# A change to a kernel

A Trainium2 kernel in Tile. Each change is traced through the code before it is run; then its result is given, and at the end why.

## The inputs

From the reference program:

~~~python
kernel_name = 'mk_seq_preln_d1_jaxref_r8_92c32f'
~~~

The reference program's inputs, by name, type and shape:

~~~text
L0_attn_x: float32 [16, 256, 128]
L0_attn_norm_w: float32 [128]
L0_attn_op_w: float32 [128, 128]
L0_attn_op_b: float32 [128]
L0_attn_f_in_w: float32 [514, 64]
L0_attn_f_conv_w: float32 [384, 4]
L0_attn_f_conv_b: float32 [384]
L0_attn_f_dt_bias: float32 [2]
L0_attn_f_A_log: float32 [2]
L0_attn_f_D: float32 [2]
L0_attn_f_gnorm_w: float32 [128]
L0_attn_f_outp_w: float32 [64, 128]
L0_attn_b_in_w: float32 [514, 64]
L0_attn_b_conv_w: float32 [384, 4]
L0_attn_b_conv_b: float32 [384]
L0_attn_b_dt_bias: float32 [2]
L0_attn_b_A_log: float32 [2]
L0_attn_b_D: float32 [2]
L0_attn_b_gnorm_w: float32 [128]
L0_attn_b_outp_w: float32 [64, 128]
L0_ffn_gate_w: float32 [64, 128]
L0_ffn_gate_bias: float32 [64]
L0_ffn_Wg: float32 [64, 88, 128]
L0_ffn_Wu: float32 [64, 88, 128]
L0_ffn_Wd: float32 [64, 128, 88]
L0_ffn_Sg: float32 [176, 128]
L0_ffn_Su: float32 [176, 128]
L0_ffn_Sd: float32 [128, 176]
~~~

## The kernel

This version passes the check below. Parts that the changes do not touch are left out, as marked.

~~~python
from contextlib import ExitStack
import concourse.bass as bass
import concourse.tile as tile
from concourse import mybir
from concourse.masks import make_identity
from concourse._compat import with_exitstack
F32 = mybir.dt.float32
F32R = mybir.dt.float32r
I32 = mybir.dt.int32
AF = mybir.ActivationFunctionType
ALU = mybir.AluOpType
AX = mybir.AxisListType
PE = mybir.EngineType.PE
SP = mybir.EngineType.SP
ACT = mybir.EngineType.Activation
P = 128
NB = 16
L = 256
H = 128
E = 64
IH = 88
HW = H + E
RW = HW + 1
EPS = 1e-5
SENT = -3.0e38
BIG = 524288.0
NTK = NB * L // 128
TPE = NTK + 1
NT = (8 * NTK + E - 1 + 3) // 4 * 4
NACC = 3
XZ = 2
NTS = 292
GROUPS = (2, 2, 2, 2, 2, 2, 2, 2)
SO = (0, 3, 6)
YO = (0, 3, 6)
OO = (0, 5, 10)
BO = (0, 1, 3)
DO = (0, 0, 0)
LO = (0, 0, 1)
LBB = 3
FS = 6
LLB = 2
NS = 3
PRE = 4
XZB = 8
BCB = 3
XQB = 6
@with_exitstack
def block_kernel(ctx: ExitStack, tc: tile.TileContext, a: dict, out: bass.AP):
    nc = tc.nc
    vec, act, pe, pool, sp = nc.vector, nc.scalar, nc.tensor, nc.gpsimd, nc.sync
    cst = ctx.enter_context(tc.tile_pool(name="cst", bufs=1))
    dr = ctx.enter_context(tc.tile_pool(name="dr", bufs=1, space=bass.MemoryType.DRAM))
    attn = ctx.enter_context(ExitStack())
    pa = attn.enter_context(tc.tile_pool(name="pa", bufs=1, space=bass.MemoryType.PSUM))
    def psa(name):
        k = {"psu": "u", "pst": "u", "psp": "p", "psb": "b", "pss": "s", "psy": "y",
             "pso": "g", "psg": "g", "psw": "s"}[name[:3]]
        return pa.tile([P, 512], F32, tag="ps" + k, name=name, bufs=2 if k == "p" else 1)
    def psm(name):
        return pa.tile([P, 512], F32, tag="psr", name=name)
    def sm(hp, shape, dt, tag, n, name, **kw):
        w = 1
        for x in shape[1:]:
            w *= x
        t = hp.tile([shape[0], w * 2 // n], dt, tag=tag, name=name, **kw)[:, 0:w]
        return t if len(shape) == 2 else t.rearrange("p (a b) -> p a b", b=shape[2])
# ... lines 68 to 86 left out
        act.activation(q, g, AF.Silu, scale=-1.0)
# ... lines 88 to 96 left out
    xp = ctx.enter_context(tc.tile_pool(name="xp", bufs=1))
    xt = {}
    def load_x(b):
        t = xp.tile([P, 2, H], F32, name=f"xt{b}")
        sp.dma_start(t, a["x"][b * L:(b + 1) * L, :].rearrange("(i p) c -> p i c", p=P))
        xt[b] = t
    for b in range(PRE):
        load_x(b)
    def norm1(p2, b0, n):
        nt = 2 * n
        mv = sm(p2, [P, nt, 2], F32, "mv", n, f"mv{b0}")
        for g in range(n):
            for i in range(2):
                st = p2.tile([P, 6], F32, tag="st", name="st", bufs=3)
                vec.bn_stats(st, xt[b0 + g][:, i, :])
                vec.bn_aggr(mv[:, g * 2 + i, :], st)
        ve = sm(p2, [P, 2, nt], F32, "ve", n, "ve")
        vec.tensor_scalar(ve[:, 0, :], mv[:, :, 1], EPS, None, ALU.add)
        vec.tensor_scalar(ve[:, 1, :], mv[:, :, 1], 1.0 + EPS, EPS * EPS, ALU.mult, ALU.add)
        sc = sm(p2, [P, 2, nt], F32, "s12", n, "s12")
        small_rsqrt(p2, sc, ve, [P, 2, nt], "ra", n)
        ms = sm(p2, [P, 2, nt], F32, "ms12", n, "ms12")
        vec.scalar_tensor_tensor(ms, sc, -1.0, mv[:, :, 0].unsqueeze(1).to_broadcast([P, 2, nt]), ALU.mult, ALU.mult)
        vec.tensor_scalar(sc[:, 0, :], sc[:, 0, :], 1.0, None, ALU.add)
        return sc[:, 0, :], sc[:, 1, :], ms[:, 0, :], ms[:, 1, :]
    p0 = ctx.enter_context(tc.tile_pool(name="p0", bufs=2))
    early = norm1(p0, 0, GROUPS[0])
    wgu = cst.tile([P, E, 176], F32, name="wgu")
    used = [0]
    def tmp(rows, *shape):
        n = 1
        for v in shape:
            n *= v
        t = wgu.rearrange("p e i -> p (e i)")[0:rows, used[0]:used[0] + n]
        used[0] += n
        if len(shape) == 1:
            return t
        ax = " ".join("abc"[:len(shape)])
        return t.rearrange(f"p ({ax}) -> p {ax}", **dict(zip("abc", shape)))
    ident = cst.tile([P, P], F32, name="ident")
    make_identity(nc, ident)
    id2 = cst.tile([P, 4, P], F32, name="id2")
# ... lines 139 to 141 left out
    WB, WA, WC = [], [], []
    prm = cst.tile([P, 16], F32, name="prm")
    act.dma_start(prm, a["prm"])
    nw, gn, da_, dd_ = prm[:, 0:2], prm[:, 2:4], prm[:, 8:12], prm[:, 12:16]
    CB = [prm[:, 4 + 2 * d:6 + 2 * d] for d in range(2)]
# ... lines 147 to 160 left out
    onesf = cst.tile([P, P], F32, name="onesf")
    pool.memset(onesf, 1.0)
    onesr = cst.tile([P, P], F32R, name="onesr")
    vec.tensor_copy(onesr, onesf)
    trin = cst.tile([P, P], F32R, name="trin")
# ... lines 166 to 170 left out
    negr = cst.tile([P, P], F32R, name="negr")
    vec.tensor_scalar(negr, onesf, -1.0, None, ALU.mult)
    uinc = cst.tile([E, E], F32, name="uinc")
# ... lines 174 to 176 left out
    iot = cst.tile([E, NT], F32, name="iot")
    pool.iota(iot, pattern=[[1, NT]], base=0, channel_multiplier=0,
              allow_small_or_imprecise_dtypes=True)
    ecol = cst.tile([E, 1], F32, name="ecol")
    pool.iota(ecol, pattern=[[0, 1]], base=0, channel_multiplier=1, allow_small_or_imprecise_dtypes=True)
    e63 = cst.tile([E, 1], F32, name="e63")
    vec.tensor_scalar(e63, ecol, float(E - 1), None, ALU.is_equal)
    erow = cst.tile([1, E], F32, name="erow")
    pool.iota(erow, pattern=[[1, E]], base=0, channel_multiplier=0, allow_small_or_imprecise_dtypes=True)
    crow = cst.tile([1, E], F32R, name="crow")
    vec.tensor_scalar(crow, erow, float(TPE * P), float(P), ALU.mult, ALU.add)
    zero = cst.tile([P, RW], F32, name="zero")
    pool.memset(zero, 0.0)
    pool.iota(zero[:, HW:RW].bitcast(I32), pattern=[[0, 1]], base=0, channel_multiplier=1)
    trow = cst.tile([P, NTK], I32, name="trow")
    pool.iota(trow, pattern=[[P, NTK]], base=P, channel_multiplier=1)
    hr = cst.tile([E, 388], F32R, name="hr")
    vec.tensor_copy(hr, hf)
    vec.tensor_tensor(hr[32:64, :], hf[32:64, :], hr[32:64, :].bitcast(F32), ALU.subtract)
    BR = [hr[:, 0:130], hr[:, 130:260]]
    OB = hr[:, 260:388]
    for d in range(2):
        wi, cw = wi2[:, d, :], cw2[:, d]
        wb = cst.tile([P, 514], F32, name=f"wb{d}")
        wa = cst.tile([P, 384], F32, name=f"wa{d}")
# ... lines 202 to 211 left out
        ps = psa(f"pswc{d}")
        pe.matmul(ps[:, 0:P], ow2[:, d, :], op2[:, d, :], start=True, stop=True)
        wc = cst.tile([P, P], F32, name=f"wc{d}")
        vec.tensor_scalar(wc, ps[:, 0:P], gn[:, d:d + 1], None, ALU.mult)
        WC.append(wc)
    nA = cst.tile([P, 4], F32, name="nA")
# ... lines 218 to 228 left out
    p1 = attn.enter_context(tc.tile_pool(name="p1", bufs=1))
    p2 = attn.enter_context(tc.tile_pool(name="p2", bufs=2))
    SB = [[cst.tile([P, 260], F32, name=f"sb{d}_{k}") for k in range(NS)] for d in range(2)]
# ... lines 232 to 234 left out
    wgate = cst.tile([P, E], F32, name="wgate")
    gbias = cst.tile([P, E], F32, name="gbias")
    wsh = cst.tile([P, 352], F32, name="wsh")
    hT = cst.tile([P, NTK, P], F32, name="hT")
    zac = cst.tile([P, H], F32, name="zac")
    wsd = cst.tile([IH, 2, H], F32, name="wsd")
    wd = cst.tile([IH, E, H], F32, name="wd")
    DA = dr.tile([8 * NB, P], F32, name="da")
    XD = dr.tile([E * TPE + 1, P, RW], F32, name="xd")
    AC = [dr.tile([(NTK + 1) * P, H], F32, name=f"ac{i}") for i in range(NACC)]
    def load_ffn(i, after):
        def hold(t):
            vec.tensor_copy(t, after[0:t.shape[0], :])
        if i == 0:
            sp.dma_start(wgate, a["gatew"])
            sp.dma_start(gbias, a["gateb"].partition_broadcast(P))
        elif i == -1:
            sp.dma_start(XD[E * TPE], zero)
            for q in range(4):
                sp.dma_start(XD[0:E * TPE].rearrange("(e t) p h -> t p e h", t=TPE)[0, :, q * 16:(q + 1) * 16],
                             zero.unsqueeze(1).to_broadcast([P, 16, RW]))
        elif i < 9:
            q = i - 1
            hold(wgu[:, q * 8, 0:1])
            sp.dma_start(wgu[:, q * 8:(q + 1) * 8, :], a["wgu"][:, q * 8:(q + 1) * 8, :])
        elif i < 13:
            q = i - 9
            hold(wd[:, q * 16, 0:1])
            sp.dma_start(wd[:, q * 16:(q + 1) * 16, :], a["wd"][:, q * 16:(q + 1) * 16, :])
        elif i < 13 + NACC:
            q = i - 13
            if q == 0:
                hold(wsh[:, 0:1])
                sp.dma_start(wsh, a["wsh"])
                sp.dma_start(wsd, a["wsd"])
                hold(zac[:, 0:1])
                vec.memset(zac, 0.0)
            sp.dma_start(AC[q][0:P, :], zac)
            for n0 in (0, NTK // 2):
                n1 = n0 + NTK // 2
                sp.dma_start(AC[q][P * (n0 + 1):P * (n1 + 1), :].rearrange("(n p) h -> p n h", p=P),
                             zac.unsqueeze(1).to_broadcast([P, NTK // 2, H]))
    U, T = {}, {}
    def st_norm(b, g, stats):
        s1, s2, ms1, ms2 = stats
        xn = p2.tile([P, 2, 2, 2, 64], F32, tag="xn", name=f"xn{b}", bufs=1)
        for i in range(2):
            c = g * 2 + i
            xi = xt[b][:, i, :].rearrange("p (d c) -> p d c", d=2)
            act.activation(xn[:, i], xi.unsqueeze(2).to_broadcast([P, 2, 2, 64]), AF.Identity,
                           scale=s2[:, c:c + 1], bias=ms2[:, c:c + 1])
            act.activation(xt[b][:, i, :], xt[b][:, i, :], AF.Identity, scale=s1[:, c:c + 1], bias=ms1[:, c:c + 1])
        T[b] = {"xn": xn}
    def st_u(b, d):
        xn = T[b]["xn"]
        S = SB[d][b % NS]
        psu = psa(f"psu{b}{d}")
        for i in range(2):
            pe.transpose(psu[:, i * P:(i + 1) * P], xn[:, i, d].rearrange("p k c -> p (k c)"), ident)
        for k in range(2):
            h0 = 64 * k
            sh = 4 - k
            dst = S[h0:h0 + 64, sh:sh + L]
            s_ = psu[h0:h0 + 64, 0:L]
            if d == 1:
                s_ = s_[:, ::-1]
            act.copy(dst, s_)
        U[b, d] = {"S": S}
    def st_p(b, d, dtr):
        u = U[b, d]
        S = u["S"]
        xz = p2.tile([P, 2, 256], F32, tag="xz", name=f"xz{b}{d}", bufs=XZB)
        for i in range(2):
            psp = psa(f"psp{b}{d}{i}")
            t0 = 3 + i * P
            pe.matmul(psp[:, 0:258], S[:, t0:t0 + P], WB[d][:, 0:258], start=True, stop=False)
            pe.matmul(psp[:, 0:130], onesr[0:64, :], BR[d], start=False, stop=False)
            pe.matmul(psp[:, 2:130], S[:, t0 - 2:t0 - 2 + P], WA[d][:, 0:128], start=False, stop=True)
            act.copy(dtr.rearrange("p (b d h i) -> p b d h i", i=2, d=2, h=2)[:, pos[b], d, :, i], psp[:, 0:2])
            act.activation(xz[:, i, :], psp[:, 2:258], AF.Silu)
        u["xz"] = xz
    def st_bc(b, d):
        u = U[b, d]
        S = u["S"]
        psb = psa(f"psb{b}{d}")
        for k, t in ((0, "bt"), (1, "ct")):
            o = p2.tile([P, L], F32, tag=t, name=f"{t}{b}{d}", bufs=BCB)
            pe.matmul(psb[:, k * L:(k + 1) * L], WB[d][:, 258 + k * 128:386 + k * 128], S[:, 3:3 + L],
                      start=True, stop=False)
            pe.matmul(psb[:, k * L:(k + 1) * L], WA[d][:, 128 + k * 128:256 + k * 128], S[:, 1:1 + L],
                      start=False, stop=True)
            u[t] = o
        for k, t in ((0, "bt"), (1, "ct")):
            act.activation(u[t], psb[:, k * L:(k + 1) * L], AF.Silu, bias=CB[d][:, k:k + 1])
    def st_dt(dtr, n):
        c = 8 * n
        shp = [P, c]
        av = sm(p2, shp, F32, "av", n, "av")
        vec.scalar_tensor_tensor(av, dtr, -1.0, dtr, ALU.mult, ALU.max)
        s = exp_neg(p2, None, av, shp, "ea", n)
        zz = sm(p2, shp, F32, "zz", n, "zz")
        vec.tensor_scalar(zz, s, -1.0, 2.0, ALU.mult, ALU.add)
        vec.reciprocal(zz, zz)
        vec.tensor_tensor(zz, zz, s, ALU.mult)
        ww = sm(p2, shp, F32, "ww", n, "ww")
        vec.tensor_tensor(ww, zz, zz, ALU.mult)
        po = sm(p2, shp, F32, "po", n, "po")
        vec.tensor_scalar(po, ww, 1.0 / 15, None, ALU.mult)
        for o in (13, 11, 9, 7, 5, 3):
            vec.scalar_tensor_tensor(po, po, 1.0 / o, ww, ALU.add, ALU.mult)
        vec.scalar_tensor_tensor(po, po, 1.0, zz, ALU.add, ALU.mult)
        dt = sm(p2, shp, F32, "dt", n, "dt", bufs=3)
        vec.tensor_scalar(dt, dtr, 0.0, None, ALU.max)
        vec.scalar_tensor_tensor(dt, po, 2.0, dt, ALU.mult, ALU.add)
        a2 = sm(p2, shp, F32, "a2", n, "a2")
        vec.tensor_tensor(a2.rearrange("p (b k i) -> p b k i", k=4, i=2), dt.rearrange("p (b k i) -> p b k i", k=4, i=2),
                          nA.unsqueeze(1).unsqueeze(3).to_broadcast([P, n, 4, 2]), ALU.mult)
        dA = sm(p2, shp, F32, "dA", n, "dA")
        exp_neg(p2, dA, a2, shp, "eb", n)
        vec.memset(dA[0:1, :].rearrange("p (m i) -> p m i", i=2)[:, :, 0], 0.0)
        return dA, dt
    def st_dat(b0, n, dA, dt):
        c = 8 * n
        pst = psa(f"pst{b0}")
        pe.transpose(pst[0:c, 0:P], dA, ident)
        dAT = p2.tile([16, P], F32, tag="dAT", name="dAT")[0:c, :]
        act.copy(dAT, pst[0:c, 0:P])
        sp.dma_start(DA[8 * b0:8 * b0 + c, :], dAT)
        ssq = sm(p2, [P, 4 * n], F32, "ssq", n, "ssq", bufs=3)
        for b in range(b0, b0 + n):
            T[b]["dt"] = dt
            T[b]["ssq"] = ssq[:, (b - b0) * 4:(b - b0) * 4 + 4]
        T[b0]["ssqg"] = ssq
    def st_lb(b, d):
        t = p2.tile([P, 512], F32, tag="lb", name=f"lb{b}{d}", bufs=LBB)
        r0 = 8 * b + 4 * d
        sp.dma_start(t, DA[r0:r0 + 4, :].rearrange("m t -> (m t)").partition_broadcast(P))
        U[b, d]["lb"] = t
    def st_scan(b, d):
        lb = U[b, d]["lb"]
        LL = p2.tile([P, 768], F32, tag="LL", name=f"LL{b}{d}", bufs=LLB)
        vec.tensor_tensor_scan(LL[:, 0:512], lb, id2.rearrange("p a b -> p (a b)"), 0.0, ALU.mult, ALU.add)
        for h in range(2):
            vec.tensor_tensor_scan(LL[:, 512 + h * P:512 + h * P + P], lb[:, h * 256 + P:h * 256 + 256], ident, 0.0,
                                   ALU.mult, ALU.add)
        U[b, d]["L"] = LL
    def st_m(b, d):
        u = U[b, d]
        bt, ct, LL, dt, xz = u["bt"], u["ct"], u["L"], T[b]["dt"], u["xz"]
        pss = psa(f"pss{b}{d}")
        pe.matmul(pss[:, 0:256], bt[:, 0:P], ct, start=True, stop=True)
        pe.matmul(pss[:, 256:384], bt[:, P:2 * P], ct[:, P:2 * P], start=True, stop=True)
        xd = p2.tile([P, 2, P], F32, tag="xdt", name=f"xd{b}{d}")
        for h in range(2):
            for i in range(2):
                c = pos[b] * 8 + d * 4 + h * 2 + i
                act.activation(xd[:, i, h * 64:(h + 1) * 64], xz[:, i, h * 64:(h + 1) * 64], AF.Copy, scale=dt[:, c:c + 1])
        u["xd"] = xd
        for o, w, q in ((0, 256, 0), (512, 128, 256)):
            L = LL[:, o:o + 2 * w].rearrange("p (h t) -> p h t", h=2)
            vec.tensor_tensor(L, pss[:, q:q + w].unsqueeze(1).to_broadcast([P, 2, w]), L, ALU.mult)
    def st_y(b, d):
        u = U[b, d]
        xz, xd, M, ssq = u["xz"], u["xd"], u["L"], T[b]["ssq"]
        psy = psa(f"psy{b}{d}")
        for h in range(2):
            hs = slice(h * 64, (h + 1) * 64)
            y0 = psy[:, h * 64:h * 64 + 64]
            y1 = psy[:, 128 + h * 64:128 + h * 64 + 64]
            pe.matmul(y0, M[:, h * 256:h * 256 + P], xd[:, 0, hs], start=True, stop=True)
            pe.matmul(y1, M[:, h * 256 + P:h * 256 + 256], xd[:, 0, hs], start=True, stop=False)
            pe.matmul(y1, M[:, 512 + h * P:512 + h * P + P], xd[:, 1, hs], start=False, stop=True)
        yi = psy[:, 0:256].rearrange("p (i c) -> p i c", i=2)
        for h in range(2):
            hs = slice(h * 64, (h + 1) * 64)
            vec.scalar_tensor_tensor(xz[:, :, hs], xz[:, :, hs], dd_[:, 2 * d + h:2 * d + h + 1], yi[:, :, hs],
                                     ALU.mult, ALU.add)
        gt = xz[:, :, 128:256]
        vec.tensor_tensor(gt, xz[:, :, 0:128], gt, ALU.mult)
        for i in range(2):
            c = d * 2 + i
            act.activation(xz[:, i, 0:128], gt[:, i, :], AF.Square, accum_out=ssq[:, c:c + 1])
    def st_rg(b0, n):
        vr = sm(p2, [P, 4 * n], F32, "vr", n, "vr")
        vec.tensor_scalar(vr, T[b0]["ssqg"], 1.0 / 128, EPS, ALU.mult, ALU.add)
        rg = sm(p2, [P, 4 * n], F32, "rg", n, "rg")
        small_rsqrt(p2, rg, vr, [P, 4 * n], "rg", n)
        for g in range(n):
            for d in range(2):
                gt = U[b0 + g, d]["xz"][:, :, 128:256]
                for i in range(2):
                    c = g * 4 + d * 2 + i
                    act.activation(gt[:, i, :], gt[:, i, :], AF.Copy, scale=rg[:, c:c + 1])
    def st_gt(b):
        T[b]["gT"] = []
        for d in range(2):
            gt = U[b, d]["xz"][:, :, 128:256]
            psg = psa(f"psg{b}{d}")
            for i in range(2):
                pe.transpose(psg[:, i * P:(i + 1) * P], gt[:, i, :], ident)
            gT = p2.tile([P, L], F32, tag=f"gT{d}", name=f"gT{b}{d}")
            s_ = psg[:, 0:L]
            if d == 1:
                s_ = s_[:, ::-1]
            act.copy(gT, s_)
            T[b]["gT"].append(gT)
    def st_o(b, g, mv2):
        gTs = T[b]["gT"]
        pso = psa(f"pso{b}")
        for i in range(2):
            o = pso[:, i * P:(i + 1) * P]
            pe.matmul(o, onesr[0:64, :], OB, start=True, stop=False)
            pe.matmul(o, gTs[0][:, i * P:(i + 1) * P], WC[0], start=False, stop=False)
            pe.matmul(o, gTs[1][:, i * P:(i + 1) * P], WC[1], start=False, stop=True)
        vec.tensor_tensor(xt[b], pso[:, 0:256].rearrange("p (i c) -> p i c", i=2), xt[b], ALU.add)
        for i in range(2):
            st = p2.tile([P, 6], F32, tag="st2", name="st2")
            vec.bn_stats(st, xt[b][:, i, :])
            vec.bn_aggr(mv2[:, g * 2 + i, :], st)
    def route(b0, n, state, mv2):
        nt, k0 = 2 * n, 2 * b0
        ve2 = sm(p2, [P, nt], F32, "ve2", n, "ve2")
        vec.tensor_scalar(ve2, mv2[:, :, 1], EPS, None, ALU.add)
        s3 = sm(p2, [P, nt], F32, "s3", n, "s3")
        small_rsqrt(p2, s3, ve2, [P, nt], "rc", n)
        ms3 = sm(p2, [P, nt], F32, "ms3", n, "ms3")
        vec.scalar_tensor_tensor(ms3, mv2[:, :, 0], -1.0, s3, ALU.mult, ALU.mult)
        hn = p2.tile([P, 4, RW], F32, tag="hn", name=f"hn{b0}", bufs=3)[:, 0:nt, :]
        vec.tensor_copy(hn[:, :, HW].bitcast(I32), trow[:, k0:k0 + nt])
        msk = p2.tile([P, 4, E], F32R, tag="msk", name=f"msk{b0}")[:, 0:nt, :]
        sc = p2.tile([P, 4, E], F32, tag="sc", name="sc", bufs=1)[:, 0:nt, :]
        psh = psm(f"psh{b0}")
        for g in range(n):
            for i in range(2):
                q = g * 2 + i
                act.activation(hn[:, q, 0:H], xt[b0 + g][:, i, :], AF.Identity, scale=s3[:, q:q + 1],
                               bias=ms3[:, q:q + 1])
                pe.transpose(psh[:, q * P:(q + 1) * P], hn[:, q, 0:H], ident)
        act.copy(hT[:, k0:k0 + nt, :], psh[:, 0:nt * P].rearrange("p (q s) -> p q s", q=nt))
        yield
        psl = psm(f"psl{b0}")
        for q in range(nt):
            pe.matmul(psl[:, q * E:(q + 1) * E], hT[:, k0 + q, :], wgate, start=True, stop=True)
        n8 = nt * 8
        act.activation(sc, psl[:, 0:nt * E].rearrange("p (q e) -> p q e", q=nt), AF.Sigmoid)
        ch = p2.tile([P, 4, E], F32, tag="ch", name="ch", bufs=1)[:, 0:nt, :]
        vec.tensor_tensor(ch, sc, gbias.unsqueeze(1).to_broadcast([P, nt, E]), ALU.add)
        c8 = ch.rearrange("p n (g e) -> p (n g) e", e=8)
        hi4 = sm(p1, [P, n8, 4], F32, "hi4", n, "hi4")
        lo4 = sm(p1, [P, n8, 4], F32, "lo4", n, "lo4")
        vec.tensor_tensor(hi4, c8[:, :, 0:4], c8[:, :, 4:8], ALU.max)
        vec.tensor_tensor(lo4, c8[:, :, 0:4], c8[:, :, 4:8], ALU.min)
        w = 4
        while w > 1:
            w //= 2
            h_ = sm(p1, [P, n8, w], F32, f"h_{w}", n, "h_")
            m_ = sm(p1, [P, n8, w], F32, f"m_{w}", n, "m_")
            l_ = sm(p1, [P, n8, w], F32, f"l_{w}", n, "l_")
            vec.tensor_tensor(h_, hi4[:, :, 0:w], hi4[:, :, w:2 * w], ALU.max)
            vec.tensor_tensor(m_, hi4[:, :, 0:w], hi4[:, :, w:2 * w], ALU.min)
            vec.tensor_tensor(l_, lo4[:, :, 0:w], lo4[:, :, w:2 * w], ALU.max)
            vec.tensor_tensor(l_, l_, m_, ALU.max)
            hi4, lo4 = h_, l_
        gsx = sm(p2, [P, nt, 12], F32, "gsx", n, "gsx")
# ... lines 499 to 501 left out
        yield
        m8 = sm(p2, [P, nt, 8], F32, "m8", n, "m8")
        for q in range(nt):
            vec.max(m8[:, q, :], gsx[:, q, 0:8])
        vec.memset(m8[:, :, 4:8], -SENT)
        gr = sm(p2, [P, nt, 12], F32, "gr", n, "gr")
# ... lines 508 to 515 left out
        rp = p2.tile([P, 4, E], F32, tag="rp", name="rp", bufs=1)[:, 0:nt, :]
        for q in range(nt):
            vec.max(t8[:, q, :], mk[:, q, :])
            vec.match_replace(rp[:, q, :], t8[:, q, :], mk[:, q, :], SENT)
        vec.tensor_scalar(msk, rp, -1.0e38, None, ALU.is_lt)
# ... lines 521 to 523 left out
        vec.tensor_scalar(smv, smv, 1e-20, None, ALU.add)
        vec.reciprocal(smv, smv)
        vec.scalar_tensor_tensor(hn[:, :, H:HW], sc, 2.5, smv.unsqueeze(2).to_broadcast([P, nt, E]),
                                 ALU.mult, ALU.mult)
        yield
        psk = psm(f"psk{b0}")
        for q in range(nt):
            o = psk[:, q * E:(q + 1) * E]
            pe.matmul(o, negr[0:1, :], crow, start=True, stop=False)
            pe.matmul(o, trin, msk[:, q, :], start=False, stop=(k0 + q == 0))
            cur = p2.tile([P, E], F32R, tag="cum", name=f"cum{k0 + q}", bufs=4)
            if k0 + q == 0:
                vec.tensor_copy(cur, msk[:, q, :].bitcast(F32))
            else:
                pe.matmul(o, negr, state[-1], start=False, stop=True)
                vec.tensor_tensor(cur, state[-1].bitcast(F32), msk[:, q, :].bitcast(F32), ALU.add)
            state.append(cur)
        key = p2.tile([P, 4, E], F32, tag="key", name=f"key{k0}")[:, 0:nt, :]
        vec.scalar_tensor_tensor(key, psk[:, 0:nt * E].rearrange("p (n e) -> p n e", e=E), BIG,
                                 msk.bitcast(F32), ALU.add, ALU.mult)
        k8 = sm(p2, [P, nt, 8], F32, "k8", n, "k8")
        for q in range(nt):
            vec.max(k8[:, q, :], key[:, q, :])
        idx = sm(p2, [P, nt, 8], I32, "idx", n, "idx")
        vec.tensor_scalar(idx, k8, -1.0, BIG, ALU.mult, ALU.add)
        xrows = XD.rearrange("t p h -> (t p) h")
        for q in range(nt):
            for j in range(8):
                ins = pool.indirect_dma_start(
                    out=xrows, out_offset=bass.IndirectOffsetOnAxis(ap=idx[:, q, j:j + 1], axis=0),
                    in_=hn[:, q, :], in_offset=None)
                ins = getattr(ins, "ins", ins)
                tc.declare_no_dep(ins, group="x", reason="slots of distinct (token, expert) pairs differ")
                tc.add_to_no_dep_group("x", ins)
        yield
    def tables(cum):
        pst = psm("psc")
        pe.matmul(pst[0:E, 0:2], cum, onesr[:, 0:2], start=True, stop=True)
        cnt = p1.tile([E, 1], F32, tag="cnt", name="cnt")
        vec.tensor_copy(cnt, pst[0:E, 0:1])
        ti = p1.tile([E, 1], I32, tag="ti", name="ti")
        vec.tensor_scalar(ti, cnt, 127.0, None, ALU.add)
        vec.tensor_scalar(ti, ti, 7, None, ALU.arith_shift_right)
        tf = p1.tile([E, 1], F32, tag="tf", name="tf")
        vec.tensor_copy(tf, ti)
        pse = psm("psf")
        pe.matmul(pse[0:E, 0:1], uinc, tf, start=True, stop=True)
        en = p1.tile([E, 1], F32, tag="en", name="en")
        vec.tensor_copy(en, pse[0:E, 0:1])
        st_ = p1.tile([E, 1], F32, tag="st_", name="st_")
        vec.tensor_tensor(st_, en, tf, ALU.subtract)
        cf = p1.tile([E, 2], F32, tag="cf", name="cf")
        vec.scalar_tensor_tensor(cf[:, 0:1], ecol, float(TPE * P), cnt, ALU.mult, ALU.add)
        vec.scalar_tensor_tensor(cf[:, 0:1], en, -float(P), cf[:, 0:1], ALU.mult, ALU.add)
        vec.tensor_scalar(cf[:, 0:1], cf[:, 0:1], float(P), None, ALU.add)
        vec.scalar_tensor_tensor(cf[:, 1:2], e63, float(E * TPE * P), cf[:, 0:1], ALU.mult, ALU.subtract)
        ge0 = p2.tile([P, 512], F32, tag="lb", name="ge0", bufs=LBB)[0:E, 0:NT]
        vec.tensor_scalar(ge0, iot, st_, None, ALU.is_ge)
        ge1 = p2.tile([P, 512], F32, tag="lb", name="ge1", bufs=LBB)[0:E, 0:NT]
        vec.tensor_scalar(ge1, iot, en, None, ALU.is_ge)
        psx = psm("psx0")
        pe.matmul(psx[0:1, 0:NT], onesf[0:E, 0:1], ge1, start=True, stop=True)
        eid = cst.tile([1, NT], I32, name="eid")
        vec.tensor_scalar(eid, psx[0:1, 0:NT], float(E - 1), None, ALU.min)
        psx = psm("psx1")
        pe.matmul(psx[0:1, 0:NT], cf[:, 0:1], ge0, start=True, stop=False)
        pe.matmul(psx[0:1, 0:NT], cf[:, 1:2], ge1, start=False, stop=True)
        rf = p2.tile([P, 768], F32, tag="LL", name="rf", bufs=LLB)[0:1, 0:NT]
        vec.scalar_tensor_tensor(rf, iot[0:1, :], float(P), psx[0:1, 0:NT], ALU.mult, ALU.add)
        rx = cst.tile([1, NT], I32, name="rx")
        vec.tensor_scalar(rx, rf, float(E * TPE * P), None, ALU.min)
        return eid, rx
    def regs(ap, eng, hi):
        _, v = nc.values_load_multi_w_load_instructions(
            ap, engines=[eng], min_val=0, max_val=hi,
            skip_runtime_bounds_check_because="counts and clamps keep it inside")
        return v
    def experts(eid, rx):
        xrows = XD.rearrange("t p h -> (t p) h")
        S = {}
        def load(j):
            if (j - S["j0"]) % 8 == 0:
                S["x"] = regs(rx[0:1, j:min(j + 8, S["j1"])], SP, E * TPE * P)
            xq = p3.tile([P, 4, RW], F32, tag="xq", name=f"xq{j}", bufs=XQB)
            for q in range(4):
                sp.dma_start(xq[:, q, :], xrows[bass.ds(S["x"][(j - S["j0"]) % 8 + q], P), :])
            S["xq", j] = xq
        def tx(j):
            xq = S["xq", j]
            psx = pb.tile([P, 512], F32, tag="px", name=f"px{j}")
            for q in range(4):
                pe.transpose(psx[:, q * P:(q + 1) * P], xq[:, q, 0:H], ident)
            xT = p3.tile([P, 4, P], F32, tag="xT", name=f"xT{j}")
            act.copy(xT, psx.rearrange("p (q s) -> p q s", q=4))
            S["xT", j] = xT
        def gu(j, h):
# ... lines 620 to 623 left out
            psg = pb.tile([P, 512], F32, tag="pg", name=f"pg{j}_{h}")
# ... lines 625 to 628 left out
            hh = p3.tile([P, 2, IH], F32, tag="hh", name=f"hh{j}_{h}", bufs=4)
# ... lines 630 to 632 left out
        def th(j):
            pst = pb.tile([P, 512], F32, tag="pt", name=f"pt{j}")
            for h in range(2):
                for q in range(2):
                    pe.transpose(pst[0:IH, (2 * h + q) * P:(2 * h + q + 1) * P], S["hh", j, h][:, q, :], ident)
            hT = p3.tile([IH, 4, P], F32, tag="hTe", name=f"hTe{j}")
            vec.tensor_copy(hT, pst[0:IH, :].rearrange("p (q s) -> p q s", q=4))
            S["hT", j] = hT
        def down(j):
# ... lines 642 to 644 left out
            psy = pb.tile([P, 512], F32, tag="py", name=f"py{j}")
# ... lines 646 to 648 left out
            yq = p3.tile([P, 4, H], F32, tag="yq", name=f"yq{j}", bufs=3)
# ... lines 650 to 657 left out
        def shared(b, step):
            if step == 0:
                S["sT"] = p3.tile([IH, 4, P], F32, tag="sT", name=f"sT{b}")
            if step < 2:
                i = step
                psg = pb.tile([P, 512], F32, tag="pg", name=f"psg{b}{i}")
                pe.matmul(psg[:, 0:352], hT[:, 2 * b + i, :], wsh, start=True, stop=True)
                sg = p3.tile([P, 176], F32, tag="sg", name=f"sg{b}{i}")
# ... lines 666 to 668 left out
            elif step == 2:
                pst = pb.tile([P, 512], F32, tag="pt", name=f"pst{b}")
# ... lines 671 to 675 left out
            else:
                psy = pb.tile([P, 512], F32, tag="py", name=f"psy{b}")
# ... lines 678 to 704 left out
        _, more = nc.values_load_multi_w_load_instructions(
            rx[0:1, NTS:NTS + 1], min_val=0, max_val=E * TPE * P,
            skip_runtime_bounds_check_because="counts and clamps keep it inside")
        with tc.If(more[0] < E * TPE * P):
            tiles(NTS, NT)
    def total():
        for n0 in range(0, NTK, 4):
            ts = []
            for i in range(NACC):
                t = p3.tile([P, 4, H], F32, tag=f"fs{i}", name=f"fs{i}_{n0}", bufs=3)
                (sp, act)[i % 2].dma_start(
                    t, AC[i][P * (n0 + 1):P * (n0 + 5), :].rearrange("(n p) h -> p n h", p=P))
                ts.append(t)
            for i in range(1, NACC):
                vec.tensor_tensor(ts[0], ts[0], ts[i], ALU.add)
            for g in range(2):
                vec.tensor_tensor(ts[0][:, 2 * g:2 * g + 2, :], ts[0][:, 2 * g:2 * g + 2, :], xt[n0 // 2 + g], ALU.add)
            sp.dma_start(out[P * n0:P * (n0 + 4), :].rearrange("(n p) h -> p n h", p=P), ts[0])
    cums = []
    pend = []
    def run(queue, n):
        for _ in range(n):
            while queue:
                try:
                    next(queue[0])
                    break
                except StopIteration:
                    queue.pop(0)
    def side():
        run(pend, 1)
    first, pos, gn, gix = [], {}, {}, {}
    for i, n in enumerate(GROUPS):
        first.append(sum(GROUPS[:i]))
        for b in range(first[i], first[i] + n):
            pos[b], gn[b], gix[b] = b - first[i], n, i
    at = {}
    def plan(name, item, step):
        step = max(step, at.get((name, "last"), 0))
        at[name, "last"] = step
        at.setdefault((name, step), []).append(item)
    for i, n in enumerate(GROUPS):
        u0, u1 = 2 * first[i], 2 * (first[i] + n)
        for u in range(u0, u1):
            bd = (u // 2, u % 2)
            plan("p", bd, u)
            plan("bc", bd, u + BO[n])
            plan("scan", bd, max(u + SO[n], at.get(("scan", "last"), -1) + 1))
            plan("y", bd, max(u + YO[n], at.get(("y", "last"), -1) + 1))
        plan("norm", i, u0 - 2)
        plan("dt", i, u1 - 1)
        plan("dat", i, u1 - 1 + DO[n])
        y1 = at["y", "last"]
        plan("rg", i, y1)
        for b in range(first[i], first[i] + n):
            for d in range(2):
                plan("lb", (b, d), u1 - 1 + DO[n] + LO[n] + (2 * pos[b] + d) * (n > 1))
        for b in range(first[i], first[i] + n):
            plan("gt", b, max(u0 + OO[n], y1 + 1) + pos[b])
            plan("o", b, max(u0 + OO[n], y1 + 1) + pos[b] + (n > 1))
    end = max(t for _, t in at if t != "last")
    stats, mvs, dtrs, dts = {}, {}, {}, {}
    loaded = PRE
    units = []
    for k in range(-2, end + 1):
        def todo(name):
            return at.get((name, k), [])
        for i in todo("norm"):
            while loaded < min(first[i] + GROUPS[i] + PRE, NB):
                load_x(loaded)
                loaded += 1
            stats[i] = norm1(p2, first[i], GROUPS[i]) if i else early
            n = GROUPS[i]
            mvs[i] = p2.tile([P, 4, 2], F32, tag="mv2", name=f"mv2{i}", bufs=6)[:, 0:2 * n, :]
            dtrs[i] = p2.tile([P, 16], F32, tag="dtr", name=f"dtr{i}", bufs=3)[:, 0:8 * n]
        if k == 0:
            load_ffn(0, None)
        elif k == XZ:
            load_ffn(-1, None)
        elif k >= FS:
            load_ffn(k - FS + 1, U[units[-1]]["xz"][:, 0, 0:1])
        for b in todo("gt"):
            st_gt(b)
        side()
        for b, d in todo("scan"):
            st_scan(b, d)
            st_m(b, d)
        side()
        for b in todo("o"):
            st_o(b, pos[b], mvs[gix[b]])
            if pos[b] == gn[b] - 1:
                pend.append(route(first[gix[b]], gn[b], cums, mvs[gix[b]]))
        side()
        for b, d in todo("p"):
            if d == 0:
                st_norm(b, pos[b], stats[gix[b]])
            st_u(b, d)
            st_p(b, d, dtrs[gix[b]])
            units.append((b, d))
        side()
        for b, d in todo("y"):
            st_y(b, d)
        for i in todo("rg"):
            st_rg(first[i], GROUPS[i])
        side()
        for b, d in todo("bc"):
            st_bc(b, d)
        for i in todo("dt"):
            dts[i] = st_dt(dtrs[i], GROUPS[i])
        for i in todo("dat"):
            st_dat(first[i], GROUPS[i], *dts[i])
        for b, d in todo("lb"):
            st_lb(b, d)
        side()
    while pend:
        run(pend, 1)
    tabs = tables(cums[-1])
    attn.close()
    pb = ctx.enter_context(tc.tile_pool(name="pb", bufs=2, space=bass.MemoryType.PSUM))
    p3 = ctx.enter_context(tc.tile_pool(name="p3", bufs=2))
    experts(*tabs)
    total()
def _layout(inp):
    import numpy as np
    def g(n):
        return np.asarray(inp[n])
    A = "L0_attn_"
    F = "L0_ffn_"
    r = {"x": g(A + "x").reshape(NB * L, H)}
    nw = g(A + "norm_w")
    prm = [np.concatenate([nw[d * 64:(d + 1) * 64]] * 2)[:, None] for d in range(2)]
# ... lines 835 to 848 left out
    rows = []
# ... lines 850 to 861 left out
def kernel(**inputs):
# ... lines 863 to 867 left out
    arrays, aps = {}, {}
    for name, v in _layout(inputs).items():
        arrays[f"in_{name}_dram"] = v
        aps[name] = nc.dram_tensor(f"in_{name}_dram", v.shape, _mybir.dt.from_np(v.dtype), kind="ExternalInput").ap()
    out = nc.dram_tensor("out_0_dram", (NB * L, H), F32, kind="ExternalOutput").ap()
# ... lines 873 to 877 left out
~~~

## The check

Each version is built for the chip and then run in the instruction-level simulator with its race detector on. The run must end, and the outputs must be finite and agree with the reference within bounds. A version can fail by a data race, a semaphore race, a deadlock, NaN or inf, wrong values, a read of memory that it has not written, or a refusal by the build. The simulator fills memory that was never written with NaN and refuses most reads of bytes that still belong to an earlier tile. Tile gives a tile its slot at its first write; tiles of one tag take their slots in the order in which the code first writes them, while other ready work may be reordered; a deadlock over slots is found when the kernel is built. The race detector takes semaphore waits and drains, with what follows from them, as order. Queue order serves between TensorE's matmuls and transposes, except in the row-tile case below; on another engine it does not order a compute instruction's write after an earlier compute instruction's read, whatever the distance. It also counts as data races, when nothing orders them, two engines on one PSUM bank and 32-partition quadrant, reads included; two matmuls from different row tiles of one tiling mode into one bank and quadrant; and two Pool instructions in which different Q7 cores both read or both write the same 16 partitions, the cores being counted from each operand's start partition. A wait on an engine's compute instruction covers its earlier compute instructions. Most reads of SBUF or PSUM bytes last written under another tensor's name are refused, padding included.

## Change 1, to the kernel above

~~~diff
--- before.py
+++ after.py
@@ -1,4 +1,5 @@
 from contextlib import ExitStack
+from functools import partial
 import concourse.bass as bass
 import concourse.tile as tile
 from concourse import mybir
@@ -13,6 +14,7 @@
 PE = mybir.EngineType.PE
 SP = mybir.EngineType.SP
 ACT = mybir.EngineType.Activation
+DVE = mybir.EngineType.DVE
 P = 128
 NB = 16
 L = 256
@@ -28,7 +30,8 @@
 TPE = NTK + 1
 NT = (8 * NTK + E - 1 + 3) // 4 * 4
 NACC = 3
-XZ = 2
+XZ = 0
+MS = {PE, ACT, DVE}
 NTS = 292
 GROUPS = (2, 2, 2, 2, 2, 2, 2, 2)
 SO = (0, 3, 6)
@@ -38,17 +41,212 @@
 DO = (0, 0, 0)
 LO = (0, 0, 1)
 LBB = 3
-FS = 6
+FS = 1
 LLB = 2
 NS = 3
 PRE = 4
 XZB = 8
 BCB = 3
 XQB = 6
+class Order:
+    LAT = {("PE", "PE"): 0.0, ("DVE", "DVE"): 0.13, ("Activation", "Activation"): 0.13}
+    def __init__(self, nc):
+        self.ops, self.on = [], True
+        self.acc, self.tags, self.inst = {}, {}, {}
+        self.banks, self.uses = {}, {}
+        self.prio = 0
+    def engine(self, name, real):
+        return _Engine(self, name, real)
+    @staticmethod
+    def region(ap):
+        lo = hi = 0
+        dims = [list(x) for x in ap.ap]
+        off = ap.offset
+        if str(ap.space).endswith(bass.MemoryType.DRAM):
+            for st, n in dims:
+                lo, hi = lo + min(0, st * (n - 1)), hi + max(0, st * (n - 1))
+            return 0, 1, off + lo, off + hi + 1
+        ps = 1
+        for x in ap.tensor.shape[1:]:
+            ps *= x
+        for st, n in dims[1:]:
+            lo, hi = lo + min(0, st * (n - 1)), hi + max(0, st * (n - 1))
+        p0, f0 = off // ps, off % ps
+        return p0, p0 + dims[0][1], f0 + lo, f0 + hi + 1
+    def add(self, eng, fn, writes, reads, cost, tail=0.0, skip=()):
+        i = len(self.ops)
+        deps = {}
+        for aps, w in ((reads, False), (writes, True)):
+            for ap in aps:
+                t = ap.tensor
+                if t.name in skip:
+                    continue
+                r = self.region(ap)
+                log = self.acc.get(t.name)
+                if log is None:
+                    log = self.acc[t.name] = []
+                    self.open_tile(t, i, deps)
+                keep = []
+                for j, q, wj in log:
+                    hit = q[0] < r[1] and r[0] < q[1] and q[2] < r[3] and r[2] < q[3]
+                    if hit and (w or wj) and j != i:
+                        deps[j] = max(deps.get(j, 0), int(w))
+                    if not (w and hit and r[0] <= q[0] and q[1] <= r[1] and r[2] <= q[2] and q[3] <= r[3]):
+                        keep.append((j, q, wj))
+                keep.append((i, r, w))
+                self.acc[t.name] = keep
+                u = self.uses.setdefault(t.name, [])
+                if not u or u[-1] != i:
+                    u.append(i)
+        self.ops.append([eng, fn, deps, cost, tail, self.prio])
+    def open_tile(self, t, i, deps):
+        tag = getattr(t, "tag", None)
+        if tag is None:
+            return
+        bufs = t.bufs or t.tag_meta.bufs
+        seq = self.tags.setdefault(tag, [])
+        if str(getattr(t, "_space", "")).endswith(bass.MemoryType.PSUM):
+            self.banks[t.name] = (tag, bufs)
+        elif len(seq) >= bufs:
+            for j in self.uses[seq[-bufs]]:
+                deps[j] = 1
+        seq.append(t.name)
+    def schedule(self):
+        import heapq
+        ops = self.ops
+        n = len(ops)
+        before = {}
+        for name in self.banks:
+            us = self.uses[name]
+            pes = [i for i in us if ops[i][0] == "PE"]
+            need = {j for i in us for j, w in ops[i][2].items() if (w or i in pes) and j < us[0]}
+            kind = name[:3]
+            if kind in before:
+                need.add(before[kind])
+            before[kind] = us[0]
+            for i in pes:
+                for j in need:
+                    ops[i][2].setdefault(j, 0)
+        succ = [[] for _ in range(n)]
+        left = [0] * n
+        for i, o in enumerate(ops):
+            for j in o[2]:
+                succ[j].append(i)
+            left[i] = len(o[2])
+        last = {name: set(self.uses[name]) for name in self.banks}
+        held, free = {}, dict(self.banks.values())
+        for name, us in last.items():
+            for u in us:
+                held.setdefault(u, []).append(name)
+        taken = set()
+        ready = [0.0] * n
+        avail, future, clock, parked = {}, {}, {}, {}
+        for i in range(n):
+            e = ops[i][0]
+            for m in (avail, future):
+                m.setdefault(e, [])
+            clock.setdefault(e, 0.0)
+            if not left[i]:
+                heapq.heappush(future[e], (0.0, i))
+        start = [None] * n
+        releases = []
+        for _ in range(n):
+            while True:
+                best = None
+                for e in clock:
+                    if avail[e]:
+                        t = clock[e]
+                    elif future[e]:
+                        t = max(clock[e], future[e][0][0])
+                    else:
+                        continue
+                    if best is None or t < best[0]:
+                        best = (t, e)
+                if releases and (best is None or releases[0][0] <= best[0]):
+                    t, tag = heapq.heappop(releases)
+                    free[tag] += 1
+                    for i in parked.pop(tag, []):
+                        heapq.heappush(future[ops[i][0]], (max(t, ready[i]), i))
+                    continue
+                t, e = best
+                while future[e] and future[e][0][0] <= t:
+                    i = heapq.heappop(future[e])[1]
+                    heapq.heappush(avail[e], (ops[i][5], i))
+                i = heapq.heappop(avail[e])[1]
+                need = [self.banks[x][0] for x in held.get(i, ()) if x not in taken]
+                full = [tag for tag in need if not free[tag]]
+                if not full:
+                    break
+                parked.setdefault(full[0], []).append(i)
+            for tag in need:
+                free[tag] -= 1
+            taken.update(held.get(i, ()))
+            start[i] = t
+            clock[e] = t + ops[i][3]
+            done = clock[e] + ops[i][4]
+            for name in held.get(i, ()):
+                last[name].discard(i)
+                if not last[name]:
+                    heapq.heappush(releases, (done + 0.15, self.banks[name][0]))
+            for j in succ[i]:
+                left[j] -= 1
+                ready[j] = max(ready[j], done + self.LAT.get((e, ops[j][0]), 0.17))
+                if not left[j]:
+                    heapq.heappush(future[ops[j][0]], (ready[j], j))
+        return start
+    def issue(self):
+        start = self.schedule()
+        self.on = False
+        self.start = start
+        for i in sorted(range(len(start)), key=lambda i: (start[i], i)):
+            self.ops[i][1]()
+class _Engine:
+    def __init__(self, order, name, real):
+        self._o, self._n, self._r = order, name, real
+    def __getattr__(self, m):
+        f = getattr(self._r, m)
+        o, eng = self._o, self._n
+        def call(*args, **kw):
+            if not o.on:
+                return f(*args, **kw)
+            aps = [x for x in list(args) + list(kw.values()) if hasattr(x, "ap") and hasattr(x, "tensor")]
+            out = kw["out"] if "out" in kw else args[0]
+            writes = [out] + ([kw["accum_out"]] if "accum_out" in kw else [])
+            reads = [x for x in aps if not any(x is w for w in writes)]
+            n = 1
+            for v in out.shape[1:]:
+                n *= v
+            tail = 0.0
+            if m == "dma_start":
+                c = 0.45 if eng == "SP" else 0.07
+                tail = 2.4 + n * out.shape[0] * 4 / 3.0e5
+            elif eng == "PE":
+                k = args[1]
+                w = k.shape[-1]
+                if m == "transpose":
+                    c = 0.107
+                elif k.dtype == F32R:
+                    c = max(n, 128) / 2400
+                else:
+                    c = 4 * max(n, w) / 2400
+            elif eng == "Activation":
+                c = 0.05 + n / 1200 + 0.115 * sum(hasattr(kw.get(x), "ap") for x in ("scale", "bias"))
+            elif m == "memset":
+                c = 0.02 + n / 1900
+            elif m == "reciprocal":
+                c = 0.07 + n / 160
+            elif m in ("tensor_copy", "tensor_scalar"):
+                c = 0.065 + n / 1920
+            else:
+                c = 0.065 + n / 960 + 0.06 * (m == "scalar_tensor_tensor" and hasattr(args[2], "ap"))
+            o.add(eng, lambda: f(*args, **kw), writes, reads, c, tail)
+        return call
 @with_exitstack
 def block_kernel(ctx: ExitStack, tc: tile.TileContext, a: dict, out: bass.AP):
     nc = tc.nc
-    vec, act, pe, pool, sp = nc.vector, nc.scalar, nc.tensor, nc.gpsimd, nc.sync
+    R = Order(nc)
+    vec, act, pe, pool, sp = (R.engine(n, e) for n, e in (
+        ("DVE", nc.vector), ("Activation", nc.scalar), ("PE", nc.tensor), ("Pool", nc.gpsimd), ("SP", nc.sync)))
     cst = ctx.enter_context(tc.tile_pool(name="cst", bufs=1))
     dr = ctx.enter_context(tc.tile_pool(name="dr", bufs=1, space=bass.MemoryType.DRAM))
     attn = ctx.enter_context(ExitStack())
@@ -451,6 +649,12 @@
             st = p2.tile([P, 6], F32, tag="st2", name="st2")
             vec.bn_stats(st, xt[b][:, i, :])
             vec.bn_aggr(mv2[:, g * 2 + i, :], st)
+    def scatter(rows, ix, src):
+        ins = nc.gpsimd.indirect_dma_start(out=rows, out_offset=bass.IndirectOffsetOnAxis(ap=ix, axis=0),
+                                           in_=src, in_offset=None)
+        ins = getattr(ins, "ins", ins)
+        tc.declare_no_dep(ins, group="x", reason="slots of distinct (token, expert) pairs differ")
+        tc.add_to_no_dep_group("x", ins)
     def route(b0, n, state, mv2):
         nt, k0 = 2 * n, 2 * b0
         ve2 = sm(p2, [P, nt], F32, "ve2", n, "ve2")
@@ -471,7 +675,6 @@
                                bias=ms3[:, q:q + 1])
                 pe.transpose(psh[:, q * P:(q + 1) * P], hn[:, q, 0:H], ident)
         act.copy(hT[:, k0:k0 + nt, :], psh[:, 0:nt * P].rearrange("p (q s) -> p q s", q=nt))
-        yield
         psl = psm(f"psl{b0}")
         for q in range(nt):
             pe.matmul(psl[:, q * E:(q + 1) * E], hT[:, k0 + q, :], wgate, start=True, stop=True)
@@ -499,7 +702,6 @@
         vec.memset(gsx[:, :, 8:12], -SENT)
         vec.tensor_tensor(gsx[:, :, 0:8], hi4.rearrange("p (n g) o -> p n (g o)", n=nt),
                           lo4.rearrange("p (n g) o -> p n (g o)", n=nt), ALU.add)
-        yield
         m8 = sm(p2, [P, nt, 8], F32, "m8", n, "m8")
         for q in range(nt):
             vec.max(m8[:, q, :], gsx[:, q, 0:8])
@@ -525,7 +727,6 @@
         vec.reciprocal(smv, smv)
         vec.scalar_tensor_tensor(hn[:, :, H:HW], sc, 2.5, smv.unsqueeze(2).to_broadcast([P, nt, E]),
                                  ALU.mult, ALU.mult)
-        yield
         psk = psm(f"psk{b0}")
         for q in range(nt):
             o = psk[:, q * E:(q + 1) * E]
@@ -549,13 +750,8 @@
         xrows = XD.rearrange("t p h -> (t p) h")
         for q in range(nt):
             for j in range(8):
-                ins = pool.indirect_dma_start(
-                    out=xrows, out_offset=bass.IndirectOffsetOnAxis(ap=idx[:, q, j:j + 1], axis=0),
-                    in_=hn[:, q, :], in_offset=None)
-                ins = getattr(ins, "ins", ins)
-                tc.declare_no_dep(ins, group="x", reason="slots of distinct (token, expert) pairs differ")
-                tc.add_to_no_dep_group("x", ins)
-        yield
+                R.add("Pool", partial(scatter, xrows, idx[:, q, j:j + 1], hn[:, q, :]), [],
+                      [idx[:, q, j:j + 1], hn[:, q, :]], 1.04, 2.0)
     def tables(cum):
         pst = psm("psc")
         pe.matmul(pst[0:E, 0:2], cum, onesr[:, 0:2], start=True, stop=True)
@@ -721,103 +917,51 @@
                 vec.tensor_tensor(ts[0][:, 2 * g:2 * g + 2, :], ts[0][:, 2 * g:2 * g + 2, :], xt[n0 // 2 + g], ALU.add)
             sp.dma_start(out[P * n0:P * (n0 + 4), :].rearrange("(n p) h -> p n h", p=P), ts[0])
     cums = []
-    pend = []
-    def run(queue, n):
-        for _ in range(n):
-            while queue:
-                try:
-                    next(queue[0])
-                    break
-                except StopIteration:
-                    queue.pop(0)
-    def side():
-        run(pend, 1)
-    first, pos, gn, gix = [], {}, {}, {}
-    for i, n in enumerate(GROUPS):
-        first.append(sum(GROUPS[:i]))
-        for b in range(first[i], first[i] + n):
-            pos[b], gn[b], gix[b] = b - first[i], n, i
-    at = {}
-    def plan(name, item, step):
-        step = max(step, at.get((name, "last"), 0))
-        at[name, "last"] = step
-        at.setdefault((name, step), []).append(item)
-    for i, n in enumerate(GROUPS):
-        u0, u1 = 2 * first[i], 2 * (first[i] + n)
-        for u in range(u0, u1):
-            bd = (u // 2, u % 2)
-            plan("p", bd, u)
-            plan("bc", bd, u + BO[n])
-            plan("scan", bd, max(u + SO[n], at.get(("scan", "last"), -1) + 1))
-            plan("y", bd, max(u + YO[n], at.get(("y", "last"), -1) + 1))
-        plan("norm", i, u0 - 2)
-        plan("dt", i, u1 - 1)
-        plan("dat", i, u1 - 1 + DO[n])
-        y1 = at["y", "last"]
-        plan("rg", i, y1)
-        for b in range(first[i], first[i] + n):
+    pos = {}
+    loaded = PRE
+    b0 = 0
+    load_ffn(0, None)
+    nf = 0
+    for gi, n in enumerate(GROUPS):
+        bs = range(b0, b0 + n)
+        while loaded < min(b0 + n + PRE, NB):
+            load_x(loaded)
+            loaded += 1
+        stats = norm1(p2, b0, n) if b0 else early
+        mv2 = p2.tile([P, 4, 2], F32, tag="mv2", name=f"mv2{b0}", bufs=3)[:, 0:2 * n, :]
+        dtr = p2.tile([P, 16], F32, tag="dtr", name=f"dtr{b0}", bufs=3)[:, 0:8 * n]
+        units = [(b, d) for b in bs for d in range(2)]
+        for b in bs:
+            pos[b] = b - b0
+            st_norm(b, b - b0, stats)
             for d in range(2):
-                plan("lb", (b, d), u1 - 1 + DO[n] + LO[n] + (2 * pos[b] + d) * (n > 1))
-        for b in range(first[i], first[i] + n):
-            plan("gt", b, max(u0 + OO[n], y1 + 1) + pos[b])
-            plan("o", b, max(u0 + OO[n], y1 + 1) + pos[b] + (n > 1))
-    end = max(t for _, t in at if t != "last")
-    stats, mvs, dtrs, dts = {}, {}, {}, {}
-    loaded = PRE
-    units = []
-    for k in range(-2, end + 1):
-        def todo(name):
-            return at.get((name, k), [])
-        for i in todo("norm"):
-            while loaded < min(first[i] + GROUPS[i] + PRE, NB):
-                load_x(loaded)
-                loaded += 1
-            stats[i] = norm1(p2, first[i], GROUPS[i]) if i else early
-            n = GROUPS[i]
-            mvs[i] = p2.tile([P, 4, 2], F32, tag="mv2", name=f"mv2{i}", bufs=6)[:, 0:2 * n, :]
-            dtrs[i] = p2.tile([P, 16], F32, tag="dtr", name=f"dtr{i}", bufs=3)[:, 0:8 * n]
-        if k == 0:
-            load_ffn(0, None)
-        elif k == XZ:
+                st_u(b, d)
+                st_p(b, d, dtr)
+        dts = st_dt(dtr, n)
+        st_dat(b0, n, *dts)
+        for u in units:
+            st_bc(*u)
+            st_lb(*u)
+            st_scan(*u)
+            st_m(*u)
+            st_y(*u)
+        st_rg(b0, n)
+        for b in bs:
+            st_gt(b)
+            st_o(b, b - b0, mv2)
+        route(b0, n, cums, mv2)
+        if gi == XZ:
             load_ffn(-1, None)
-        elif k >= FS:
-            load_ffn(k - FS + 1, U[units[-1]]["xz"][:, 0, 0:1])
-        for b in todo("gt"):
-            st_gt(b)
-        side()
-        for b, d in todo("scan"):
-            st_scan(b, d)
-            st_m(b, d)
-        side()
-        for b in todo("o"):
-            st_o(b, pos[b], mvs[gix[b]])
-            if pos[b] == gn[b] - 1:
-                pend.append(route(first[gix[b]], gn[b], cums, mvs[gix[b]]))
-        side()
-        for b, d in todo("p"):
-            if d == 0:
-                st_norm(b, pos[b], stats[gix[b]])
-            st_u(b, d)
-            st_p(b, d, dtrs[gix[b]])
-            units.append((b, d))
-        side()
-        for b, d in todo("y"):
-            st_y(b, d)
-        for i in todo("rg"):
-            st_rg(first[i], GROUPS[i])
-        side()
-        for b, d in todo("bc"):
-            st_bc(b, d)
-        for i in todo("dt"):
-            dts[i] = st_dt(dtrs[i], GROUPS[i])
-        for i in todo("dat"):
-            st_dat(first[i], GROUPS[i], *dts[i])
-        for b, d in todo("lb"):
-            st_lb(b, d)
-        side()
-    while pend:
-        run(pend, 1)
+        for u in units:
+            nf += 1
+            if gi >= FS:
+                load_ffn(nf - 2 * sum(GROUPS[:FS]), U[u]["xz"][:, 0, 0:1])
+        b0 += n
     tabs = tables(cums[-1])
+    with tc.manual_schedule(engines=MS):
+        R.issue()
+    for nm in R.uses:
+        if nm.startswith('mv') and not nm.startswith('mv2'): print(nm, [(u, round(R.start[u],2)) for u in R.uses[nm]])
     attn.close()
     pb = ctx.enter_context(tc.tile_pool(name="pb", bufs=2, space=bass.MemoryType.PSUM))
     p3 = ctx.enter_context(tc.tile_pool(name="p3", bufs=2))
~~~

### Trace

1. Hunks, in order.
- Imports `partial`; adds `DVE`; `XZ` 2→0, `FS` 6→1, `MS = {PE, ACT, DVE}`.
- `Order`/`_Engine`: calls on vec, act, pe, pool, sp are recorded with dependencies, list-scheduled, then replayed by `issue()` in order of start time.
- `scatter`: the indirect DMA, recorded by `R.add("Pool", ...)` with writes `[]`.
- `route` loses its yields and becomes a plain function.
- The step planner is replaced by a straight loop over eight groups; `mv2` bufs 6→3.
- `R.issue()` runs inside `tc.manual_schedule(engines=MS)`; a print loop follows; then `attn.close()`.

2. Loop counts. `load_ffn(0)` is called once before the loop. For gi=0, nf reaches 4 with no further load. For gi=1, nf is 5..8, so i = nf-4 = 1..4; the last group reaches i=28. Indices 1..15 are the ones that do something (8 for wgu, 4 for wd, NACC=3), and all are reached by nf=19. `load_ffn(-1)` is called once, at gi=0. Nothing is lost.

3. Are SBUF slots safe under reordering? `open_tile` makes a tile depend on all uses of `seq[-bufs]` recorded so far. Recording is sequential by group. xz has 4 tiles a group and bufs 8, so the tile two groups later opens after the last `hold` read. lb (3), LL (2) and bt/ct (3) are used unit by unit. mv2 (3), dt (3) and hn (3) last one group. cum(k) depends on the uses of cum(k-4), which are matmul k-3 and the next add. Even if tiles are first written out of record order, each chain modulo bufs has one live tile, so at most bufs are live in the issue order. "mv" appears in p0 and p2 under one key, which only adds edges. `deps[j] = 1` closes this.

4. Scatter omits XD from its writes, so can the zeroing be issued after the scatters? The zeroing is recorded after group 0's route. Its only tracked input is `zero`, a Pool memset and iota, so SP takes it within the first microseconds, while the scatters need idx, at the end of a whole group's chain. In issue order zeroing comes first, and Tile orders the scatters after it. The modelled timing settles this, not an edge.

5. PSUM banks. The scheduler takes a tag's bank at the first use and frees it 0.15 after the last. `need` gives every PE use of a bank the outside dependencies with `j < us[0]`. The tags hold u1, p2, b1, s1, y1, g1 and r1: eight banks, unchanged.

6. Accumulation groups sharing a bank. `add` relates two accesses only when their partition and column ranges overlap (`hit = ...`). Two groups in different columns of one bank get no edge. The Trainium skill's PSUM page says a `first_mm` matmul clears the written bits of the whole 2 KiB bank over the quadrants written, so a start between two parts of another open group makes its next matmul overwrite. Which banks hold several groups?

7. st_bc: k=0 start, k=0 accumulate, k=1 start, k=1 accumulate. All inputs predate us[0], so `need` has them ready. PE→PE latency is 0.0, so the accumulate becomes available exactly at the clock where k=1's start competes, and the heap takes the lower index. The order holds. st_y and st_o have the same property: M, xd, gT and WC all precede us[0]. st_p's three matmuls overlap in columns and chain.

8. route's psk differs. Per q the matmuls are:
`pe.matmul(o, negr[0:1, :], crow, start=True, stop=False)`
`pe.matmul(o, trin, msk[:, q, :], ...)`
`pe.matmul(o, negr, state[-1], start=False, stop=True)`.
For q≥1, `state[-1]` is the `cur` that DVE writes between the matmuls, at an index above us[0], so it is not in `need`. The starts of q=2 and q=3 depend only on `need` (msk, crow, negr, trin and the like).

9. Times on the model, with msk finished at Tm and PE and the bank free. DVE→PE latency is 0.17, so q0's first matmul can start at Tm+0.17. F32R cost is max(64,128)/2400 = 0.053. In groups after the first, q0's three end near Tm+0.33 and q1's first two near Tm+0.44. cur(k0) cannot start on DVE before Tm+0.13; its cost is 0.065+64/960 = 0.13 and its latency 0.17, so q1's third is ready at Tm+0.43 at the very earliest. The recorded normalisation operations (partly left out) have lower indices and precede cur when ready: the last alone, over 256 columns, costs above 0.3.

10. Could q1 just escape? Suppose it does, and look at q2. cur(k0+1) needs cur(k0), plus 0.13 DVE→DVE latency, 0.13 cost and 0.17 to PE: 0.39 after cur(k0) at the earliest match. PE's q1 third, q2 first and q2 second take only 0.16. q2's third is then not ready, while q3's start is. With only those candidates the heap picks q3's start, index order notwithstanding. Only PE backlog of lower-index work could hide this, in all eight groups; little such work is left in the last group's tail. So an inversion is expected.

11. Does the real issue preserve it? PE is in MS, and `issue()` calls operations by start. Matmuls are taken to follow that replay order; manual_schedule's code is not shown. On a chip, the start of q3 clears bits over all four quadrants of the bank, including q2's columns. q2's third matmul has start=False, finds clear bits and writes -state alone: crow's expert base and trin's prefix are dropped. No edge prevents it.

12. Consequence. key = (psk+BIG)*msk still selects eight experts; idx = BIG-key becomes the bare expert count, a small in-range row. Those tokens land in the low rows of XD, colliding with each other, while their true rows are never written. `load_ffn(-1)` zeroes only tile 0 of each expert and the final tile. `tables` counts tokens from cums, which stay right, so `load(j)` reads the missing rows, which hold NaN. Colliding scatter rows might also be reported as unordered writes, since all scatters are in the declared group.

13. The rest. `tables` is recorded before issue, pools close after issue, `R.start` exists, and the print has no device effect. The bodies of exp_neg, small_rsqrt, tiles, down and other parts are left out and not judged.

14. Weighing. The strongest fault is the interleaving in psk, where bank-wide clearing is not modelled by `region`. It should misplace rows and leave unwritten XD rows to be read, giving NaN in the expert path. A race report over duplicate rows, or merely wrong values, is the alternative. The forecast is failure by NaN.

Verdict before the run: it produces NaN or inf (chance of passing: 14 in 100).

### Result

The version deadlocked.

~~~text
DeadlockException: Deadlock detected!
Tile psp101_164 (needed by I-1619, InstMatmult from kernel.py::242) is waiting for a slot of tag 'psp' of pool 'pa' (bufs=2); all of that tag's slots are held by psp011_159, psp100_163.
Tile mv6_586 (needed by I-1514, InstBNStatsAggregate from kernel.py::242) is waiting for a slot of tag 'mv' of pool 'p2' (bufs=2); all of that tag's slots are held by mv2_284, mv4_435.
If the tiles on a line above must be live at the same time, raise bufs= for their tag or give some of them another tag.
  line 1017, in kernel: with _tile.TileContext(nc, schedule_with_timeline_sim=True) as tc:
~~~

## Trying a fix

DVE's aggregate I-1514 needs a slot for `mv6_586`, while `mv2_284` and `mv4_435` hold both. DVE keeps replay order, so readers of `mv2_284` queued behind I-1514 cannot free it. `psp101_164`'s wait at I-1619 is likely the knock-on. `open_tile` puts the slot's edges only on the first recorded access; the other `vec.bn_aggr(mv[:, g * 2 + i, :], st)` calls write disjoint columns and get none. One can start during group 1's `small_rsqrt`, before `mv2_284`'s last read. Trace step 3 missed this. Let every access carry those edges; larger `bufs` may only move the failure. The same slip, a tile-wide hazard guarded by `region` alone, leaves psk's matmuls unordered (steps 8 to 11); PE uses of one bank need a chain.

~~~diff
--- before.py
+++ after.py
@@ -54,5 +54,5 @@
         self.ops, self.on = [], True
         self.acc, self.tags, self.inst = {}, {}, {}
-        self.banks, self.uses = {}, {}
+        self.banks, self.uses, self.slot = {}, {}, {}
         self.prio = 0
     def engine(self, name, real):
@@ -87,4 +87,6 @@
                     log = self.acc[t.name] = []
                     self.open_tile(t, i, deps)
+                for j in self.slot.get(t.name, ()):
+                    deps[j] = 1
                 keep = []
                 for j, q, wj in log:
@@ -109,6 +111,5 @@
             self.banks[t.name] = (tag, bufs)
         elif len(seq) >= bufs:
-            for j in self.uses[seq[-bufs]]:
-                deps[j] = 1
+            self.slot[t.name] = list(self.uses[seq[-bufs]])
         seq.append(t.name)
     def schedule(self):
@@ -121,4 +122,6 @@
             pes = [i for i in us if ops[i][0] == "PE"]
             need = {j for i in us for j, w in ops[i][2].items() if (w or i in pes) and j < us[0]}
+            for j, i in zip(pes, pes[1:]):
+                ops[i][2].setdefault(j, 0)
             kind = name[:3]
             if kind in before:
~~~

No access of an SBUF tile can now be replayed before the uses of the tile whose slot it takes, so at most `bufs` tiles per tag are live. All new edges point to lower indices, so they form no cycle. The PE chain keeps each bank's starts and accumulations in recorded order, psk included. The risk left is `schedule` stalling on a held bank, left-out lines, or a fault hidden by the deadlock. A pass is somewhat likelier than not. Chance of passing: 66 in 100.

The patched version stopped with an error in the simulator.

~~~text
RuntimeError: Attempt to read from psum tensor psp410_460 but that data is in the middle of an accumulation group. 
~~~

### A second try, on top of the first

The first fault is gone: no slot deadlock is reported, and the run now reaches a second fault that the deadlock hid. The message names `psp410_460`, batch 4, `d` 1, `i` 0 in `st_p`. Its group has three matmuls, over columns 0:258, 0:130 and 2:130; only the third sets `stop=True`. The `act.copy` reads `psp[:, 0:2]`, which meets the first two ranges but not the third, so `add` gives it no edge to the closing matmul. When PE takes lower-index work after the second, the copy starts first and reads an open group. The change's `hit` test in `add` set this off. The PE chain ordered matmuls only; each bank's reads must be ordered against its PE uses too, in recorded order, whatever the columns.

~~~diff
--- before.py
+++ after.py
@@ -122,6 +122,8 @@
             pes = [i for i in us if ops[i][0] == "PE"]
             need = {j for i in us for j, w in ops[i][2].items() if (w or i in pes) and j < us[0]}
-            for j, i in zip(pes, pes[1:]):
-                ops[i][2].setdefault(j, 0)
+            for k, i in enumerate(us):
+                for j in us[:k]:
+                    if i in pes or j in pes:
+                        ops[i][2].setdefault(j, 0)
             kind = name[:3]
             if kind in before:
~~~

Every use of a PSUM tile now follows all earlier recorded PE uses of it, and every PE use follows the earlier reads, so the copy waits for the closing matmul and no group is read open. Edges still run from lower to higher index, and banks are held for recorded uses only. What remains is a stall in `schedule`, a fault in left-out lines, or wrong values that neither message has shown. A pass is likelier than not. Chance of passing: 76 in 100.

The patched version passed the check.

The run confirms the two repairs together in the simulator; the patched version was not run on a chip. It cures both faults. No run without the deadlock left out the PE chain, so the psk inversion is not shown. The second try adds edges in both directions between reads and PE uses; the second message calls only for those that hold a read back. The first try's moment inside `small_rsqrt` rests on left-out lines, and its remark on larger `bufs` was not tried. The first try's "get none" holds for direct edges only: the fourth aggregate already waited through `tag="st"`, `bufs=3`. The patch gives up reading finished columns of a bank, such as `psb`'s first half, before its later matmuls. The scatter's empty write list still leaves its order after the zeroing to modelled time.

## Why change 1 failed

The wait for a reused slot must bind every operation that could be a tile's first write, since Tile gives the slot at the first write. That comes from the check's rules; the missing edges come from the code.

The second rule is the simulator's: with these matmuls, it refuses a read of PSUM before the matmul that closes its group, even one over other columns. The Trainium skill's PSUM page says that the hardware allows a synchronised read of a partial sum inside a group. The third matmul of `st_p` does not write columns 0:2, so the values that the refused copy asked for were already final.

Before the change no recorded order was replayed: Tile ordered the same lines itself.

On a chip. The build stops while the instructions are being ordered, so no program exists and nothing reaches a chip.

The trace in hindsight. Step 3 went wrong. It closed with "`deps[j] = 1` closes this", taking an edge on a tile's first recorded operation to cover whichever operation is issued first. `if log is None` beside the disjoint slices showed otherwise, so its claim of at most bufs live tiles in issue order fails. `mv2`, filled the same way in `st_o`, had the same gap.

Step 6 saw that disjoint columns get no edge, but steps 7 to 12 compared matmuls with matmuls. Step 7 passed `st_p` because its three matmuls chain, and did not ask whether the `act.copy` of two columns waits for the third. The second message showed that it did not.

The psk inversion of steps 8 to 12 remains plausible from the code, but no run showed it: the first version stopped in the build, and both later ones already chained the matmuls of a bank. The forecast of NaN was not borne out.

In step 10, 0.13 + 0.13 + 0.17 is 0.43, not 0.39; the argument is unchanged.

To carry over. When a change replaces Tile's ordering with a recorded and replayed order, check that the wait for a reused slot binds every operation that could be the tile's first write, especially where several operations fill disjoint parts of one tile. To pass the simulator with matmuls called as they are here, each PSUM read must also wait for the matmul that closes its group, whatever columns that matmul writes.
